# A change to a kernel

A Trainium2 kernel in raw Bass. Each change is traced through the code before it is run; then its result is given, and at the end why.

## The inputs

From the reference program:

~~~python
kernel_name = 'mk_flamingo_gated_d2_seqx_r8_74f243'
~~~

The reference program's inputs, by name, type and shape:

~~~text
x: float32 [32, 128, 128]
ctx_1024: float32 [32, 128, 128]
g_xattn: float32 [2]
g_ffn: float32 [2]
L0_xattn_Wq: float32 [128, 128]
L0_xattn_bq: float32 [128]
L0_xattn_Wk: float32 [128, 128]
L0_xattn_bk: float32 [128]
L0_xattn_Wv: float32 [128, 128]
L0_xattn_bv: float32 [128]
L0_xattn_Wo: float32 [128, 128]
L0_xattn_bo: float32 [128]
L0_ffn_wg1: float32 [128, 32]
L0_ffn_bg1: float32 [32]
L0_ffn_wg2: float32 [32, 40]
L0_ffn_bg2: float32 [40]
L0_ffn_We: float32 [20, 128, 128]
L0_ffn_be: float32 [20, 128]
L1_xattn_Wq: float32 [128, 128]
L1_xattn_bq: float32 [128]
L1_xattn_Wk: float32 [128, 128]
L1_xattn_bk: float32 [128]
L1_xattn_Wv: float32 [128, 128]
L1_xattn_bv: float32 [128]
L1_xattn_Wo: float32 [128, 128]
L1_xattn_bo: float32 [128]
L1_ffn_k0: bool [256, 512]
L1_ffn_k1: bool [512, 512]
L1_ffn_k2: bool [512, 128]
L1_ffn_s0: float32 []
L1_ffn_s1: float32 []
L1_ffn_s2: float32 []
~~~

## The kernel

This version passes the check below. Parts that the changes do not touch are left out, as marked.

~~~python
from contextlib import ExitStack
import numpy as np
import concourse.bass as bass
from concourse import mybir
F32 = mybir.dt.float32
F16 = mybir.dt.float16
BF16 = mybir.dt.bfloat16
U8 = mybir.dt.uint8
I32 = mybir.dt.int32
ALU = mybir.AluOpType
ACT = mybir.ActivationFunctionType
AX = mybir.AxisListType
SEQS, T, D = 32, 128, 128
GB = 4
GROUPS = SEQS // GB
W = GB * T
H, HD = 16, 8
QUADS, PLACES = 4, 4
# ... lines 19 to 22 left out
EQ = 4
# ... lines 24 to 28 left out
EXTRA = 1
NE = 6
NE4 = 8
BUFS = 3
# ... lines 33 to 55 left out
def build(nc, a, out):
    ctx = ExitStack()
    with ctx:
# ... lines 59 to 64 left out
        X = sb("X", [T, SEQS + GB * EXTRA, D])
# ... lines 66 to 69 left out
        rstd = sb("rstd", [T, GB])
        nmean = sb("nmean", [T, GB])
        shift = sb("shift", [T, GB])
        xn = sb("xn", [T, GB, D])
        xnT = sb("xnT", [D, W])
        XN2T = sb("XN2T", [D, GROUPS * W])
        ctxg = [sb(f"ctxg{u}", [D, W]) for u in range(2)]
        QS = [sb(f"QS{u}", [D, 4, W], F16) for u in range(2)]
        KS = [sb(f"KS{u}", [D, 4, W], F16) for u in range(2)]
        Qst = [sb(f"Qst{u}", [128, QUADS, W], F16) for u in range(BUFS)]
        Kst = [sb(f"Kst{u}", [128, QUADS, W], F16) for u in range(BUFS)]
        Vpad = [sb(f"Vpad{u}", [T, GB, VH, 32]) for u in range(BUFS)]
        Eq = [sb(f"Eq{k}", [T, QUADS, T]) for k in range(6)]
        rowmax = sb("rowmax", [T, GB, PLACES, QUADS])
        halfneg = sb("halfneg", [T, GB])
        mparts = sb("mparts", [T, GB, PLACES, 2, QUADS], F16)
        mT = [sb(f"mT{u}", [32, W], F16) for u in range(2)]
        Oraw = sb("Oraw", [128, 2, W])
        Otok = sb("Otok", [T, GB, QUADS, PLACES, HD])
        rden = sb("rden", [T, GB, QUADS, PLACES])
        On = sb("On", [128, 2, W])
        hT = sb("hT", [2 * HID + 1, W])
# ... lines 92 to 96 left out
        WH = [Qst[2][:, k, :] for k in range(4)] + [Kst[2][:, 0, :]]
        WL = [Kst[2][:, k, :] for k in range(1, 4)] + [Qst[0][:, k, :] for k in range(2)]
        XH = [Qst[0][:, 2, :], Kst[0][:, 0, :]]
        XL = [Qst[0][:, 3, :], Kst[0][:, 1, :]]
        EF = [Eq[k][:, :, :].rearrange("d i t -> d (i t)") for k in range(6)]
        SB = [EF[0:2], EF[2:4], EF[4:6], EF[0:2], [Oraw[:, k, :] for k in range(2)]]
        scratch = [XN2T[:, k * W:(k + 1) * W] for k in range(6)]
        zmin, zexp, zmax = ({"q": scratch[2 * k], "k": scratch[2 * k + 1]} for k in range(3))
        den = sb("den", [128, W])
        dens = [den[:, :], On[:, 1, :]]
        E4 = [Eq[k][:, :, :] for k in (2, 3, 4, 5, 0, 1)] + [Oraw[:, k, :].rearrange("s (i t) -> s i t", i=PLACES) for k in range(2)]
        phiQ = [sb(f"phiQ{u}", [128, W]) for u in range(2)]
        phiK = sb("phiK", [T, GB, D])
        Wq0 = sb("Wq0", [D, D]); Wk0 = sb("Wk0", [D, D]); Wv0 = sb("Wv0", [D, D]); Wo0 = sb("Wo0", [D, D])
        Wq1 = sb("Wq1", [D, D]); Wk1 = sb("Wk1", [D, D]); Wv1 = sb("Wv1", [D, D]); Wo1 = sb("Wo1", [D, D])
        cols = sb("cols", [128, 6])
# ... lines 113 to 117 left out
        BEd = sb("BEd", [128, W])
# ... lines 119 to 122 left out
        idf = sb("idf", [128, 128]); idb = sb("idb", [128, 128], BF16); idh = sb("idh", [128, 128], F16)
# ... lines 124 to 127 left out
        iotaI = sb("iotaI", [T, E], I32); rank = sb("rank", [T, E])
        xh, xl = Qst[1][:, 0, :], Qst[1][:, 1, :]
        u0h, u0l, u1h, u1l = (tile[:, :, :] for tile in (Kst[1], Kst[0], Kst[2], Qst[0]))
        M0, M1, PA0, PA1, PB0, PB1, PO0, PO1 = (bank(n) for n in ("M0", "M1", "PA0", "PA1", "PB0", "PB1", "PO0", "PO1"))
        PA, PB, PO = [PA0, PA1, PO1], [PB0, PB1], [PO0, PO1]
        RING = [PB0, PB1, PA0, PA1]
        VBANKS, SBANKS = [(PA0, PA1), (PB0, PB1)], [PO1, PO0]
# ... lines 135 to 141 stand in the diff
                     "t2_ps t2_ready hid_ps hid_ready log_ps lmax lexp gates_done moe_consts "
                     "gt_ps gt_ready bias_ps vec_ps y_mixed act_ps act_mixed mix_add x_high x_low we_scaled we_high we_low x2_ready prep_rest "
                     "t3_ps t3_ready q3_ps q3_min q3_exp q3_max q3_phi q3_hi q3_lo "
                     "v3_ps v3_hi v3_lo k3_ps k3_min k3_exp k3_max k3_phi k3_ready z3_ps vclear "
                     "p4b_even p4b_odd p4_aD p4_cp p4_aP p4_pv p4_den p4_o p4_y x3_ready p4_xb "
                     "t4_ps x4_hi x4_lo l1_ps u0_hi u0_lo l2_ps u1_hi u1_lo l3_ps out_ready out_done").split():
            S[name] = sem(name)
        STACKED = [[sem(f"stacked{u}_quad{q}") for q in range(QUADS)] for u in range(BUFS)]
        PER_QUAD = 16 * 2
        STACKED4 = (GROUPS + 1) // BUFS * PER_QUAD
# ... lines 152 to 157 left out
        def known(n, least):
            return isinstance(n, int) and n < least
# ... lines 160 to 169 left out
        def keys_bank(n):
            return PB0 if n == 0 else M0
        def uses(n):
            return n // BUFS + 1
        def gate_tiles(m):
# ... lines 175 to 177 left out
            one, two, both = (M1[:, 2 * GB * E * r:2 * GB * E * r + width * E].rearrange("t (s e) -> t s e", e=E) for r in range(3))
            return [one, one, two, both, ONE[:, 0:width, :]]
        LAST_MAXIMA = 8 * GROUPS - 8 - LEAD
        def key_banks(pair):
            return (PA0, PA1) if pair > LAST_MAXIMA and pair % 2 else (PB0, PB1)
# ... lines 183 to 189 left out
        def column(src):
            return a[src].rearrange("(p a) -> p a", a=1)
# ... lines 192 to 194 left out
        def _(sp):
            xg = a["x"].rearrange("b t d -> t b d")
            sp.dma_start(X[:, 0:GB, :], xg[:, 0:GB, :]).then_inc(S["x_first"], 16)
            sp.dma_start(ctxg[0][:, :], a["ctxT"][:, 0:W]).then_inc(S["ctx0_in0"], 16)
            sp.dma_start(X[:, GB:2 * GB, :], xg[:, GB:2 * GB, :]).then_inc(S["x_second"], 16)
            sp.dma_start(ctxg[1][:, :], a["ctxT"][:, W:2 * W]).then_inc(S["ctx0_in1"], 16)
            sp.dma_start(gates[:, 0:2], a["g_xattn"].partition_broadcast(128)).then_inc(S["gates_in"], 16)
            sp.dma_start(gates[:, 2:4], a["g_ffn"].partition_broadcast(128)).then_inc(S["gates_in"], 16)
            for j, src in enumerate(("s0", "s1", "s2")):
                sp.dma_start(sc[:, j:j + 1], a[src].partition_broadcast(128)).then_inc(S["gates_in"], 16)
            sp.dma_start(Wo0[:, :], a["WoT0"]).then_inc(S["w_wo"], 16)
            sp.dma_start(bo0[:, :], a["bo0"].partition_broadcast(128)).then_inc(S["w_wo"], 16)
            sp.dma_start(X[:, 2 * GB:SEQS, :], xg[:, 2 * GB:SEQS, :]).then_inc(S["x_rest"], 16)
            def stack(dst, src, u, q):
                sp.dma_start(dst[u][:, q, :], src[32 * q:32 * q + 32, :, :]).then_inc(STACKED[u][q], 16)
            def stack_keys(n):
                sp.wait_ge(S["k_hi"], n + 1)
# ... lines 212 to 237 stand in the diff
            sp.wait_ge(S["ctx0_in1"], 16 * 4)
            sp.wait_ge(S["v_ps"], GROUPS)
            sp.dma_start(ctxg[0][:, :], a["ctxT"][:, 0:W]).then_inc(S["ctx1_in0"], 16)
            sp.dma_start(ctxg[1][:, :], a["ctxT"][:, W:2 * W]).then_inc(S["ctx1_in1"], 16)
            def stack_queries(n, u):
                sp.wait_ge(S["q3_hi"], n + 1)
                sp.wait_ge(S["q3_lo"], n + 1)
                for q in range(QUADS):
                    stack(Qst, QS[u], 1 - u, q)
            def next_ctx(n, u):
                sp.wait_ge(S["k3_ps"], n)
                sp.dma_start(ctxg[1 - u][:, :], group(a["ctxT"], n + 1, W)).then_inc(S[f"ctx1_in{1 - u}"], 16)
            def linear_group(n, g, u, t):
# ... lines 251 to 254 left out
                if not known(n, 2):
                    sp.wait_ge(S["p4_pv"], n * 16 - 16)
                if known(n, 1):
                    stack_queries(n, u)
                sp.wait_ge(S["v3_hi"], n + 1)
                sp.wait_ge(S["v3_lo"], n + 1)
                for q in range(QUADS):
                    stack(Kst, KS[u], 1 - u, q)
# ... lines 263 to 265 left out
            attention_schedule(sp, linear_group)
            sp.wait_ge(S["ctx1_in0"], 16 * 5)
            og = out.rearrange("b t d -> t b d")
            with sp.Fori(0, GROUPS) as n:
                sp.wait_ge(S["out_ready"], n + 1)
                sp.dma_start(og[:, bass.ds(n * GB, GB), :], X[:, bass.ds(n * GB, GB), :]).then_inc(S["out_done"], 16)
            sp.wait_ge(S["out_done"], 16 * GROUPS)
        @block.scalar
        def _(act):
            for j, dst, src, bias, done in ((1, Wk0, "WkT0", "bk0", "w_keys"), (0, Wq0, "WqT0", "bq0", "w_queries"),
                                            (2, Wv0, "WvT0", "bv0", "w_values")):
                act.dma_start(dst[:, :], a[src]).then_inc(S[done], 16)
                act.dma_start(cols[:, j:j + 1], column(bias)).then_inc(S[done], 16)
            scale_q = float(1.0 / np.sqrt(np.float32(HD)))
            def parts_read(u, count):
                for q in range(QUADS):
                    act.wait_ge(STACKED[u][q], count)
            def ln_norm(i, at, read, reads):
                act.wait_ge(S["ln_rstd"], at + 1)
                if reads is not None:
                    act.wait_ge(S[read], reads)
                src = group(X, i)
                for b in range(GB):
                    last = nc.scalar.activation(xn[:, b, :], src[:, b, :], ACT.Identity, bias=shift[:, b:b + 1],
                                                scale=rstd[:, b:b + 1])
                last.then_inc(S["normed"], 1)
            def normalised_t(n, count):
                act.wait_ge(S["xnT_ps"], count)
                if not known(n, 1):
                    act.wait_ge(S["q_ps"], n)
                nc.scalar.copy(xnT[:, :], M0[:, :]).then_inc(S["xnT_ready"], 1)
            def gate_input(n):
                act.wait_ge(S["t2_ps"], n + 1)
                nc.scalar.activation(group(XN2T, n, W), M0[:, :], ACT.Copy, scale=SCALE1).then_inc(S["t2_ready"], 1)
            def gate_gelu(m):
# ... lines 301 to 306 left out
                nc.scalar.activation(hT[0:rows, :], M0[0:rows, :], ACT.Gelu, bias=bg1[0:rows, :],
                                     scale=1 / SCALE1).then_inc(S["hid_ready"], 1)
# ... lines 309 to 313 left out
            def weights_scaled(k):
# ... lines 315 to 317 left out
                nc.scalar.activation(span, span, ACT.Copy, scale=SCALE1).then_inc(S["we_scaled"], 1)
            def weights_high(k):
# ... lines 320 to 322 left out
                nc.scalar.copy(WH[k].rearrange("d (e n) -> d e n", e=EQ), We[:, EQ * k:EQ * k + EQ, :])\
                  .then_inc(S["we_high"], 1)
            def inputs_high(n):
# ... lines 326 to 328 left out
                elif n > 1:
                    act.wait_ge(S["vec_ps"], EQUADS * (n - 1))
                    act.wait_ge(S["act_ps"], 2 * EQUADS * (n - 1))
                nc.scalar.copy(XH[n % 2], group(XN2T, n, W)).then_inc(S["x_high"], 1)
            def gates_by_expert(m):
                act.wait_ge(S["gt_ps"], m + 1)
                if m > 0:
                    act.wait_ge(S["bias_ps"], BATCHES[m][0])
                width = len(BATCHES[m])
                nc.scalar.activation(GTr[:, 0:width, :], (M1 if m else M0)[:, 0:width * T].rearrange("c (j t) -> c j t", j=width),
# ... lines 339 to 348 stand in the diff
                act.wait_ge(S["k_ps"], n + 1)
                nc.scalar.activation(KS[0][:, 0:2, :], keys_bank(n)[:, :].unsqueeze(1).broadcast_to([128, 2, W]),
                                     ACT.Identity, bias=cols[:, 1:2]).then_inc(S["k_hi"], 1)
            def values_by_token(n):
                act.wait_ge(S["v_ps"], n + 1)
                if known(n, BUFS):
                    act.wait_ge(S["vpad_clear"], 1)
                else:
                    act.wait_ge(S["pv_done"], 16 * (n - BUFS + 1))
                vin = M1[:, :].rearrange("t (b c) -> t b c", b=GB)
                vout = Vpad[n % BUFS][:, :, :, :].rearrange("t b h c -> t b (h c)")
                for i in range(PLACES):
                    at = 32 * i + HD * (i % 3)
                    last = nc.scalar.copy(
                        vout.rearrange("t b (q e) -> t b q e", e=D)[:, :, :, at:at + HD],
                        vin.rearrange("t b (q e) -> t b q e", e=32)[:, :, :, HD * i:HD * i + HD])
                last.then_inc(S["v_ready"], 1)
            def maxima_t(n):
                act.wait_ge(S["m_ps"], n + 1)
                if not known(n, 2):
                    act.wait_ge(S[f"m_in{(n - 2) % BUFS}"], uses(n - 2) * 64)
                nc.scalar.copy(mT[n % 2][:, :], M0[0:32, :]).then_inc(S["m_T"], 1)
            def raw_out(n, half):
# ... lines 372 to 374 left out
                nc.scalar.copy(Oraw[:, :, half * (W // 2):(half + 1) * (W // 2)], PO0[:, :].rearrange("c (r w) -> c r w", r=2))\
                  .then_inc(S["o_raw"], 1)
            def normalised_out(n):
# ... lines 378 to 380 left out
                nc.scalar.copy(On[:, 0, :], M1[:, :]).then_inc(S["o_norm"], 1)
            def exponentials(n, pair):
                for c in (2 * pair, 2 * pair + 1):
                    done = n * 16 + c
                    act.wait_ge(S["pb_ps"], done + 1)
                    if done >= NE:
                        act.wait_ge(S["pv_done"], done + 1 - NE)
                    nc.scalar.activation(Eq[c % NE][:, :, :].rearrange("s q t -> s (q t)"), key_banks(8 * n + pair)[c % 2][:, :], ACT.Exp)\
                      .then_inc(S["e_exp"], 1)
# ... lines 390 to 399 stand in the diff
            nc.scalar.activation(tg[:, :], gates[:, :], ACT.Tanh)
            nc.scalar.activation(sg[:, :], sc[:, :], ACT.Sign).then_inc(S["tanh_done"], 1)
            ln_norm(1, 1, "xnT_ps", 1)
            for s in range(SLOTS):
                n, p = divmod(s, 8)
                if p == 0 and n < GROUPS - 1:
                    normalised_t(n + 1, n + 2)
# ... lines 407 to 410 left out
                if p == 2 and n < GROUPS - 1:
                    queries_high(n + 1)
# ... lines 413 to 422 left out
                if p == 6 and n < GROUPS:
                    ln_norm((n + 2) % GROUPS, n + 2, "xnT_ps" if n < GROUPS - 1 else "t2_ps", min(n + 2, GROUPS) if n < GROUPS - 1 else 1)
# ... lines 425 to 434 left out
                if n == GROUPS and p == 4:
                    ln_norm(2, LN2 + 2, "t2_ps", 2)
            raw_out(GROUPS - 1, 1)
            def linear_t(n, count):
# ... lines 439 to 441 left out
                nc.scalar.copy(xnT[:, :], M0[:, :]).then_inc(S["t3_ready"], 1)
            def scaled_products(g, k):
                for i in range(2):
# ... lines 445 to 447 left out
                    elif g > 0 and k == 4:
                        act.wait_ge(S["x2_ready"], g)
                    elif g > 0:
                        act.wait_ge(S["mix_add"], 8 * (g - 1) + (6, 2, 4)[k] + i + 1)
                    for j in range(EQ):
                        last = nc.scalar.activation(SB[k][i][:, j * D:(j + 1) * D], SBANKS[i][:, j * D:(j + 1) * D], ACT.Identity,
                                                    scale=gates_of(g)[:, 2 + i, EQ * k + j:EQ * k + j + 1])
# ... lines 455 to 492 left out
            def lin_q_hi(n, u, t):
                act.wait_ge(S["q3_phi"], n + 1)
                nc.scalar.activation(QS[u][:, 0:3:2, :], phiQ[u][:, :].unsqueeze(1).broadcast_to([128, 2, W]), ACT.Copy,
                                     scale=SCALE1).then_inc(S["q3_hi"], 1)
            def lin_k_exp(n, u, t):
# ... lines 498 to 500 left out
                nc.scalar.activation(zmax["k"], M1[:, :], ACT.Relu).then_inc(S["k3_max"], 1)
# ... lines 502 to 515 left out
            def lin_queries_max(n, u, t):
# ... lines 517 to 519 left out
                nc.scalar.activation(zmax["q"], M1[:, :], ACT.Relu, bias=cols[:, 3:4]).then_inc(S["q3_max"], 1)
            def lin_values_high(n, u, t):
                act.wait_ge(S["v3_ps"], n + 1)
                parts_read(1 - u, STACKED4 if t is None else t * PER_QUAD + (STACKED4 + PER_QUAD))
                nc.scalar.activation(KS[u][:, 0:2, :], M0[:, :].unsqueeze(1).broadcast_to([128, 2, W]),
                                     ACT.Identity, bias=cols[:, 4:5]).then_inc(S["v3_hi"], 1)
# ... lines 526 to 565 left out
            def x_hi(n):
                act.wait_ge(S["t4_ps"], n + 1)
                nc.scalar.copy(xh[:, :], M0[:, :]).then_inc(S["x4_hi"], 1)
            def relu_hi(dst, ready, done, n, chunks=range(FC)):
                for f in chunks:
                    act.wait_ge(S[ready], n * FC + (f + 1))
                    nc.scalar.activation(dst[:, f, :], RING[f][:, :], ACT.Relu).then_inc(S[done], 1)
# ... lines 573 to 587 left out
        def _(pool):
            g_ = nc.gpsimd
            step = Steps(pool, S["pool_step"])
# ... lines 591 to 598 left out
            g_.tensor_copy(idh[:, :], idf[:, :]).then_inc(S["pool_consts"], 1)
# ... lines 600 to 605 left out
            def power(i):
                pool.wait_ge(S["ln_var"], i + 1)
                if not known(i, 1):
                    pool.wait_ge(S["normed"], i)
                g_.tensor_tensor(rstd[:, :], veps[:, :], halfneg[:, :], ALU.pow).then_inc(S["ln_pow"], 1)
                pool.wait_ge(S["ln_pow"], i + 1)
                g_.tensor_tensor(shift[:, :], nmean[:, :], rstd[:, :], ALU.mult).then_inc(S["ln_rstd"], 1)
# ... lines 613 to 615 left out
            last.then_inc(S["kq_const"], 1)
# ... lines 617 to 626 left out
            def xb_add(bias, g, used, ready):
                if not known(g, 1):
                    pool.wait_ge(S[used], g)
                g_.tensor_tensor(XB[:, :, :], group(X, g), bias[:, :].unsqueeze(1).broadcast_to([T, GB, D]), ALU.add)\
                  .then_inc(S[ready], 1)
# ... lines 632 to 639 left out
            def load(dst, src):
                rest.append(pool.dma_start(dst, src).then_inc(S["w_rest"], 16))
# ... lines 642 to 684 left out
            def mix_group(g):
                def inputs_low(n):
                    pool.wait_ge(S["x_high"], n + 1)
                    g_.tensor_tensor(XL[n % 2], group(XN2T, n, W), XH[n % 2], ALU.subtract).then_inc(S["x_low"], 1)
# ... lines 689 to 694 left out
                for k in range(1, EQUADS):
# ... lines 696 to 701 left out
                    for i in range(2):
# ... lines 703 to 705 left out
                        g_.tensor_tensor(SB[k][i], SB[k][i], SB[k - 1][i], ALU.add).then_inc(S["mix_add"], 1)
# ... lines 707 to 711 left out
                g_.tensor_tensor(late, late, Oraw[:, :, 0:D], ALU.add).then_inc(S["x2_ready"], 1)
            def lin_phi_q(n, u, t):
# ... lines 714 to 717 left out
                g_.tensor_tensor(phiQ[u][:, :], zmax["q"], zexp["q"], ALU.add).then_inc(S["q3_phi"], 1)
            def lin_phi_k(n, u, t):
# ... lines 720 to 724 left out
                g_.tensor_tensor(phiK[:, :, :].rearrange("t b d -> t (b d)"), zmax["k"], zexp["k"], ALU.add)\
# ... lines 726 to 749 left out
        def _(dve):
            v = nc.vector
            step = Steps(dve, S["dve_step"])
            def ln_stats(i, at):
                src = group(X, i)
                if not known(at, 1):
                    dve.wait_ge(S["ln_rstd"], at)
                for b in range(GB):
                    last = v.bn_stats(stats[:, b, :], src[:, b, :])
                step(last)
                v.memset(veps[:, :], EPS)
                for b in range(GB):
                    last = v.bn_aggr(mv[:, b, :], stats[:, b, :])
                step(last)
                v.tensor_scalar_mul(nmean[:, :], mv[:, :, 0], -1.0)
                v.tensor_tensor(veps[:, :], veps[:, :], mv[:, :, 1], ALU.add).then_inc(S["ln_var"], 1)
# ... lines 766 to 768 left out
            step(v.reduce_sum(unit[:, :], idf[:, :].rearrange("p (c k) -> p k c", k=ROWS), AX.X))
# ... lines 770 to 772 left out
            step(v.tensor_tensor(ramp[:, 1, :], ramp[:, 1, :], unit[:, :], ALU.mult))
            step(v.reduce_sum(place[:, :], ramp[:, 1, :], AX.X))
            v.tensor_scalar(later_keys[:, :], ramp[:, 0, :], place[:, :], NEG, ALU.is_gt, ALU.mult)
            v.tensor_copy(later_rows[:, :].rearrange("p (c z) -> p c z", z=T + ROWS)[:, :, 0:ROWS - 1],
                           unit[:, 0:ROWS - 1].unsqueeze(1).broadcast_to([T, PLACES, ROWS - 1]))
            for c in range(1, PLACES):
                filled = v.tensor_copy(later_rows[:, c * T:c * T + ROWS * c], unit[:, ROWS - 1:ROWS].broadcast_to([T, ROWS * c]))
# ... lines 780 to 787 stand in the diff
                dve.wait_ge(S["tanh_done"], 1)
                dve.wait_ge(S["w_wo"], W_WO)
                dve.wait_ge(S["bo_ps"], 1)
                v.tensor_scalar_mul(Wo0[:, :], Wo0[:, :], tg[:, 0:1]).then_inc(S["prep_wo"], 1)
                step(v.tensor_tensor(bo0[:, :], bo0[:, :], PO1[:, 0:D], ALU.add))
                v.tensor_scalar_mul(bo0[:, :], bo0[:, :], tg[:, 0:1]).then_inc(S["prep_bo"], 1)
            def prepare_rest():
# ... lines 795 to 801 left out
                step(v.tensor_tensor(bk1[:, :], bk1[:, :], bkcut[:, :], ALU.subtract))
                step(v.tensor_copy(bkcut[:, :], bk1[:, :]))
                v.tensor_copy(BK[32:33, :], bkcut[32:33, :])
                step(v.tensor_tensor(bk1[:, :], bk1[:, :], bkcut[:, :], ALU.subtract))
# ... lines 806 to 809 left out
                step(v.tensor_tensor(w0[:, :], k0[:, 0, :], k0[:, 1, :], ALU.subtract))
                v.tensor_scalar_mul(w0[:, :], w0[:, :], sg[:, 2:3])
                v.tensor_scalar(w1[:, :, :], k1[:, :, :], fac[:, 1:2], fac[:, 2:3], ALU.mult, ALU.subtract)
                v.tensor_scalar(w2[:, :, :], k2[:, :, :], 2.0, -1.0, ALU.mult, ALU.add)
# ... lines 814 to 817 left out
            def by_token(g):
# ... lines 819 to 821 left out
                heads = lambda ps: ps[:, :].rearrange("t (b q r) -> t b q r", b=GB, q=QUADS)
                first, second = heads(M0), heads(M1)
                v.reciprocal(rden[:, :, :, 0:3], first[:, :, :, 24:27])
                step(v.reciprocal(rden[:, :, :, 3], second[:, :, :, 24]))
                for b in range(GB):
                    v.tensor_tensor(Otok[:, b, :, 0:3, :], first[:, b, :, 0:24].rearrange("t q (i e) -> t q i e", i=3),
                                    rden[:, b, :, 0:3].unsqueeze(3).broadcast_to([T, QUADS, 3, HD]), ALU.mult)
                v.tensor_tensor(Otok[:, :, :, 3, :], second[:, :, :, 0:HD],
                                rden[:, :, :, 3].unsqueeze(3).broadcast_to([T, GB, QUADS, HD]), ALU.mult).then_inc(S["o_tok"], 1)
            def queries_low(n):
                dve.wait_ge(S["q_hi"], n + 1)
                v.scalar_tensor_tensor(QS[0][:, 1, :], M1[:, :], cols[:, 5:6], QS[0][:, 0, :], ALU.add, ALU.subtract)\
                 .then_inc(S["q_lo"], 1)
            def keys_low(n):
                dve.wait_ge(S["k_hi"], n + 1)
                v.scalar_tensor_tensor(KS[0][:, 2, :], keys_bank(n)[:, :], cols[:, 1:2], KS[0][:, 0, :], ALU.add, ALU.subtract)\
                 .then_inc(S["k_lo"], 1)
            def maxima(n, pair):
# ... lines 840 to 842 left out
                for j in range(2):
# ... lines 844 to 846 left out
                    v.reduce_max(rowmax[:, b, i, :], PA[c % 3][:, :].rearrange("t (q s) -> t q s", q=QUADS), AX.X)\
# ... lines 848 to 857 left out
            def add_y(g):
                dve.wait_ge(S["xb_ready"], g + 1)
                dve.wait_ge(S["y_ps"], g + 1)
                v.tensor_tensor(group(X, g).rearrange("t b d -> t (b d)"), XB[:, :, :].rearrange("t b d -> t (b d)"),
                                M1[:, :], ALU.add).then_inc(S["x1_ready"], 1)
            flat = "t s e -> t (s e)"
            def gate_stage(m, k):
                width = len(BATCHES[m]) * GB
                most = red[:, 0:width]
                over = most.unsqueeze(2).broadcast_to([T, width, E])
                ranks = rank[:, :].unsqueeze(1).broadcast_to([T, width, E])
                shifted, weights, others, marks, first = gate_tiles(m)
                logits = M1[:, 0:width * E].rearrange("t (s e) -> t s e", e=E)
# ... lines 871 to 873 left out
                def mark_first(one):
                    step(v.reduce_max(most, marks, AX.X))
# ... lines 876 to 878 left out
                if k == 5:
                    dve.wait_ge(S["log_ps"], m + 1)
                    step.later(v.reduce_max(most, logits, AX.X))
                elif k == 6:
                    v.tensor_tensor(shifted, logits, over, ALU.subtract).then_inc(S["lmax"], 1)
                elif k == 8:
                    dve.wait_ge(S["lexp"], m + 1)
                    step(v.reduce_sum(most, weights, AX.X))
                    step.later(v.reciprocal(most, most))
                elif k == 9:
                    step(v.tensor_tensor(weights, weights, over, ALU.mult))
                    step.later(v.reduce_max(most, weights, AX.X))
                elif k == 10:
                    mark_max(weights)
                elif k == 11:
                    mark_first(first)
                elif k == 12:
                    step(v.scalar_tensor_tensor(others.rearrange(flat), first.rearrange(flat), -2.0, weights.rearrange(flat),
                                                ALU.mult, ALU.add))
                    step.later(v.reduce_max(most, others, AX.X))
                elif k == 13:
                    mark_max(others)
                elif k == 14:
                    mark_first(marks)
                elif k == 15:
                    step(v.tensor_tensor(first, first, marks, ALU.add))
# ... lines 905 to 915 left out
            def weights_low(k):
                dve.wait_ge(S["we_high"], k + 1)
                if k == 3:
                    dve.wait_ge(S["pb_ps"], (GROUPS - 1) * 16)
                v.tensor_tensor(WL[k].rearrange("d (e n) -> d e n", e=EQ), We[:, EQ * k:EQ * k + EQ, :],
                                WH[k].rearrange("d (e n) -> d e n", e=EQ), ALU.subtract).then_inc(S["we_low"], 1)
            def inputs_low(n):
# ... lines 923 to 929 stand in the diff
                if p == 0 and 1 <= n <= GROUPS:
                    maxima_split(n - 1)
                if p == 6 and 2 <= n:
                    by_token(n - 2)
                if s == 2:
                    dve.wait_ge(S["x_rest"], 16)
                if p == 2 and n < GROUPS:
                    ln_stats((n + 2) % GROUPS, n + 2)
                if n < GROUPS:
                    maxima(n, p)
                if p == 0 and 3 <= n:
                    add_y(n - 3)
                if p == 2 and n < GROUPS - 1:
                    queries_low(n + 1)
# ... lines 944 to 954 left out
                if n == GROUPS and p == 2:
                    ln_stats(2, LN2 + 2)
# ... lines 957 to 963 left out
            def add_bias(g):
                dve.wait_ge(S["bias_ps"], g + 1)
                mix.settle()
                x = group(X, g).rearrange("t b d -> t (b d)")
                mix.later(v.tensor_tensor(x, x, M0[:, :], ALU.add))
            def mix_pair(g, k):
                dve.wait_ge(S["vec_ps"], EQUADS * g + k + 1)
                for j in range(EQ):
                    for b, ps in enumerate(VBANKS[(EQUADS * g + k) % 2]):
                        if k == 2 and j == 0:
                            mix.settle()
                        elif mix.n > 1:
                            mix.behind(1)
                        x = X[:, g * GB + b, :]
                        mix.later(v.scalar_tensor_tensor(x, ps[:, j * D:(j + 1) * D], gates_of(g)[:, b, EQ * k + j:EQ * k + j + 1],
                                                         x, ALU.mult, ALU.add))
# ... lines 980 to 1013 left out
            def x_lo(n):
                dve.wait_ge(S["x4_hi"], n + 1)
                v.tensor_tensor(xl[:, :], M0[:, :], xh[:, :], ALU.subtract).then_inc(S["x4_lo"], 1)
            def add_y4(g):
                dve.wait_ge(S["p4_xb"], g + 1)
                dve.wait_ge(S["p4_y"], g + 1)
                v.tensor_tensor(group(X, g).rearrange("t b d -> t (b d)"), XB[:, :, :].rearrange("t b d -> t (b d)"),
                                M1[:, :], ALU.add).then_inc(S["x3_ready"], 1)
            def denominators(g, u):
                dve.wait_ge(S["z3_ps"], g + 1)
                v.tensor_tensor(dens[u], phiQ[u][:, :], M0[:, :], ALU.mult).then_inc(S["p4_den"], 1)
# ... lines 1025 to 1034 left out
            def lin_queries_min(n, u, t):
# ... lines 1036 to 1038 left out
                v.tensor_scalar(zmin["q"], M1[:, :], cols[:, 3:4], 0.0, ALU.add, ALU.min).then_inc(S["q3_min"], 1)
# ... lines 1040 to 1043 left out
            def lin_keys_min(n, u, t):
# ... lines 1045 to 1047 left out
                v.tensor_scalar_min(zmin["k"], M1[:, :], 0.0).then_inc(S["k3_min"], 1)
# ... lines 1049 to 1101 left out
            def relu_lo(dst, hi, hi_done, done, n, chunks=range(FC)):
                for f in chunks:
                    dve.wait_ge(S[hi_done], n * FC + (f + 1))
                    v.scalar_tensor_tensor(dst[:, f, :], RING[f][:, :], 0.0, hi[:, f, :], ALU.max, ALU.subtract)\
                     .then_inc(S[done], 1)
            relu_lo(u0l, u0h, "u0_hi", "u0_lo", 0)
            add_y4(GROUPS - 1)
            def mlp_out(n):
                dve.wait_ge(S["l3_ps"], n + 1)
                x = group(X, n).rearrange("t b d -> t (b d)")
                v.scalar_tensor_tensor(x, M1[:, :], fac[:, 0:1], x, ALU.mult, ALU.add).then_inc(S["out_ready"], 1)
# ... lines 1113 to 1128 left out
        def _(pe):
            mm = nc.tensor.matmul
            def transposes(dst, src, done):
                for b in range(GB):
                    last = nc.tensor.transpose(dst[:, b * T:(b + 1) * T], src[:, b, :], idf[:, :])
                last.then_inc(S[done], 1)
            def cols_of(b):
                return slice(b * T, (b + 1) * T)
            pe.wait_ge(S["pool_consts"], 1)
            def project_by_token(u, wv, done):
                for b in range(GB):
                    last = mm(M1[:, cols_of(b)], ctxg[u][:, cols_of(b)], wv[:, :], start=True, stop=True)
                last.then_inc(S[done], 1)
            def place_scores(u, p):
                b, first = p // 2, 2 * (p % 2)
                for q in range(QUADS):
                    for j, done in enumerate(("p4b_even", "p4b_odd")):
# ... lines 1146 to 1148 left out
                        if q == QUADS - 1:
                            last.then_inc(S[done], 1)
            def turn(u_of_n, t, j_static):
                return j_static + 1 if t is None else t + u_of_n
            def transposed(n, free, frees, at, done):
                pe.wait_ge(S["normed"], n + (at + 1))
# ... lines 1155 to 1157 left out
            def gate_transposes(n):
                pe.wait_ge(S["normed"], n + (LN2 + 1))
                if known(n, 1):
                    pe.wait_ge(S["k_hi"], GROUPS)
                    pe.wait_ge(S["k_lo"], GROUPS)
# ... lines 1163 to 1170 left out
            def gate_hidden(m):
# ... lines 1172 to 1175 left out
                elif known(m, 2):
# ... lines 1177 to 1179 left out
                for j, n in enumerate(BATCHES[m]):
                    last = mm(M0[HID * j:HID * j + HID, :], wg1[:, :], group(XN2T, n, W), start=True, stop=True,
                              tile_position=(0, HID * j))
                last.then_inc(S["hid_ps"], 1)
            def gate_logits(m):
# ... lines 1185 to 1188 left out
                elif known(m, 2):
# ... lines 1190 to 1193 left out
                for b in range(GB):
                    last = mm(M1[:, 0:width * GB * E].rearrange("t (j b e) -> t j b e", j=width, b=GB)[:, :, b, :], hT[:, cols_of(b)],
                              wg2[:, 0:width, :], start=True, stop=True)
                last.then_inc(S["log_ps"], 1)
            def transpose_gates(m):
# ... lines 1199 to 1201 left out
                for j, n in enumerate(BATCHES[m]):
                    last = nc.tensor.transpose((M1 if m else M0)[:, j * T:(j + 1) * T], gates_of(n).rearrange("t b e -> t (b e)"),
                                               idf[:, :])
                last.then_inc(S["gt_ps"], 1)
            PAIRS_BEHIND = 2
            def masked(n, pair):
# ... lines 1208 to 1213 left out
                for c in range(PLACES):
                    for j in range(2):
                        i = 2 * (pair % 2) + j
                        rows = slice(ROWS * i, ROWS * i + ROWS)
                        mm(PA[(first + j) % 3][:, :].rearrange("t (q s) -> t q s", q=QUADS)[:, :, ROWS * c:ROWS * c + ROWS],
                           later_rows[rows, c * T:c * T + T], later_keys[rows, :].unsqueeze(1).broadcast_to([ROWS, QUADS, ROWS]),
                           start=c == 0, stop=False, tile_position=(rows.start, 0))
            def maxima_score(n, pair, q, j):
                u, b, i = n % BUFS, pair // 2, 2 * (pair % 2) + j
                rows = slice(ROWS * i, ROWS * i + ROWS)
                last = mm(PA[(n * 16 + 2 * pair + j) % 3][:, q * T:(q + 1) * T], Qst[u][rows, q, cols_of(b)], Kst[u][rows, q, cols_of(b)],
                          start=False, stop=q == QUADS - 1, tile_position=(rows.start, 0))
                if q == QUADS - 1:
                    last.then_inc(S["pa_ps"], 1)
            def key_score(n, pair, q, j):
                u, b, i = n % BUFS, pair // 2, 2 * (1 - pair % 2) + j
                rows = slice(ROWS * i, ROWS * i + ROWS)
                last = mm(key_banks(8 * n + pair)[j][:, q * T:(q + 1) * T], Kst[u][rows, q, cols_of(b)], Qst[u][rows, q, cols_of(b)],
                          start=True, stop=True, tile_position=(rows.start, 0))
# ... lines 1233 to 1239 stand in the diff
                    if keys[1] == 0:
                        pe.wait_ge(S[f"m_in{keys[0] % BUFS}"], uses(keys[0]) * 64)
                    at = keys[0] * 8 + keys[1]
                    if at == LAST_MAXIMA + 1:
                        pe.wait_ge(S["pa_free"], GROUPS * 16)
                    if at > LAST_MAXIMA + 1:
                        pe.wait_ge(S["e_exp"], 2 * at - 2)
                    elif at >= 1:
                        pe.wait_ge(S["e_exp"], 2 * at)
                for q in range(QUADS):
                    for j in range(2):
                        if maxima:
                            maxima_score(*maxima, q, j)
                        if keys:
                            key_score(*keys, q, j)
            def weigh_values(n, pair):
                b, place = pair // 2, (pair // 2) % 2
                if pair == 0:
                    pe.wait_ge(S["v_ready"], n + 1)
                if pair % 4 == 0 and (n or pair):
                    pe.wait_ge(S["o_raw"], 2 * n + pair // 4)
                for j in range(2):
                    c, i = 2 * pair + j, 2 * (1 - pair % 2) + j
                    pe.wait_ge(S["e_masked"], n * 16 + c + 1)
                    for q in range(QUADS):
                        last = mm(PO0[32 * q:32 * q + 32, cols_of(2 * (i // 3) + place)], Vpad[n % BUFS][:, b, PLACES * q + i, :],
                                  Eq[c % NE][:, q, :], start=i == 2, stop=i == 1, tile_position=(0, 32 * q))
# ... lines 1267 to 1276 stand in the diff
            def keys(n):
                if n:
                    pe.wait_ge(S["xnT_ready"], n + 1)
                pe.wait_ge(S[f"ctx0_in{n % 2}"], 16 * (n // 2 + 1))
                if not known(n, 2):
                    pe.wait_ge(S["m_T"], n - 1)
                mm(keys_bank(n)[:, :], Wk0[:, :], ctxg[n % 2][:, :], start=True, stop=True).then_inc(S["k_ps"], 1)
            def values(n):
                if n == 0:
                    pe.wait_ge(S["w_values"], W_OWN)
                if n < GROUPS - 1:
                    pe.wait_ge(S["q_hi"], n + 2)
                    pe.wait_ge(S["q_lo"], n + 2)
# ... lines 1290 to 1292 left out
            def next_normalised(n):
                pe.wait_ge(S["normed"], n + 1)
                pe.wait_ge(S["k_hi"], n)
                pe.wait_ge(S["k_lo"], n)
                if not known(n, 4):
                    pe.wait_ge(S["o_tok"], n - 3)
                transposes(M0, xn, "xnT_ps")
            def maxima_turned(n):
                pe.wait_ge(S["m_split"], n + 1)
                if n + 2 < GROUPS:
                    pe.wait_ge(S["xnT_ready"], n + 3)
                else:
                    pe.wait_ge(S["t2_ready"], n + 3 - GROUPS)
                for b in range(GB):
                    last = mm(M0[0:32, cols_of(b)], mparts[:, b, :, :, :].rearrange("t i r q -> t (i r q)"), idh[:, :],
                              start=True, stop=True)
                last.then_inc(S["m_ps"], 1)
            def out_by_token(n):
                pe.wait_ge(S["o_raw"], 2 * n + 2)
                if n + 3 < GROUPS:
                    pe.wait_ge(S["k_hi"], n + 4)
                    pe.wait_ge(S["k_lo"], n + 4)
# ... lines 1315 to 1322 left out
                if n + 2 < GROUPS:
                    pe.wait_ge(S["v_ready"], n + 3)
                else:
                    pe.wait_ge(S["x1_ready"], n)
                for part, dst in enumerate((M0, M1)):
                    for b in range(GB):
                        last = nc.tensor.transpose(dst[:, cols_of(b)], Oraw[:, part, cols_of(b)], idf[:, :])
                    last.then_inc(S["ot_ps"], 1)
            def out_by_feature(n):
                pe.wait_ge(S["o_tok"], n + 1)
                for b in range(GB):
                    last = nc.tensor.transpose(M1[:, cols_of(b)], Otok[:, b, :, :, :].rearrange("t q i e -> t (q i e)"), idf[:, :])
                last.then_inc(S["on_ps"], 1)
            def project_out(n):
                pe.wait_ge(S["o_norm"], n + 1)
                if known(n, 1):
                    pe.wait_ge(S["prep_wo"], 1)
                for b in range(GB):
                    last = mm(M1[:, cols_of(b)], On[:, 0, cols_of(b)], Wo0[:, :], start=True, stop=True)
# ... lines 1342 to 1350 stand in the diff
            for s in range(SLOTS + 1):
                n, p = divmod(s, 8)
                if p == 0 and n < GROUPS - 1:
                    next_normalised(n + 1)
                if p == 0 and n in (GROUPS - 1, GROUPS, GROUPS + 1):
                    gate_transposes(n - (GROUPS - 1))
                if p == 1 and 1 <= n <= GROUPS:
                    maxima_turned(n - 1)
                if p == 2 and n < GROUPS - 1:
                    queries(n + 1)
# ... lines 1361 to 1379 left out
            def products(g, k, b, ps):
                own = XH[g % 2][:, cols_of(b)]
                mm(ps[:, :], own, WH[k], start=True, stop=False)
                mm(ps[:, :], own, WL[k], start=False, stop=False)
                return mm(ps[:, :], XL[g % 2][:, cols_of(b)], WH[k], start=False, stop=True)
            def for_vector(g, k):
# ... lines 1386 to 1390 left out
                for b, ps in enumerate(VBANKS[d % 2]):
                    last = products(g, k, b, ps)
# ... lines 1393 to 1398 left out
            def weighted_bias(g):
# ... lines 1400 to 1404 left out
                mm(M0[:, :], GTr[:, g - BATCHES[batch_of(g)][0], :], BEd[:, :], start=True, stop=True).then_inc(S["bias_ps"], 1)
            def mix_group(g):
# ... lines 1407 to 1410 left out
                if g == GROUPS - 2:
                    pe.wait_ge(S["normed"], LN3 + 1)
# ... lines 1413 to 1442 left out
            def lin_queries(n, u, t):
# ... lines 1444 to 1449 left out
                mm(M1[:, :], Wq1[:, :], xnT[:, :], start=True, stop=True).then_inc(S["q3_ps"], 1)
            def lin_values(n, u, t):
# ... lines 1452 to 1454 left out
                mm(M0[:, :], Wv1[:, :], ctxg[u][:, :], start=True, stop=True).then_inc(S["v3_ps"], 1)
# ... lines 1456 to 1470 left out
            def lin_next_transposed(n, u, t):
                pe.wait_ge(S["normed"], n + (LN3 + 1))
                pe.wait_ge(S["p4_den"], n)
                transposes(M0, xn, "t3_ps")
            def linear_group(n, g, u, t):
                ug = 1 - u
                jg = (1 if known(g, 1) else GROUPS // 2) if t is None else (t + 1 if u == 0 else t + 2)
                def scores(p):
                    if p == 0:
                        for q in range(QUADS):
                            pe.wait_ge(STACKED[u][q], jg * PER_QUAD + STACKED4)
# ... lines 1482 to 1499 left out
                for p in range(8):
# ... lines 1501 to 1516 left out
                    if p == 6 and n is None:
                        pe.wait_ge(S["normed"], LN4 + 1)
# ... lines 1519 to 1545 left out
            def mlp_first(n):
                pe.wait_ge(S["x4_lo"], n + 1)
                for f in range(FC):
# ... lines 1549 to 1552 left out
                    mm(RING[f][:, :], w0[:, cols_f], xl[:, :], start=False, stop=True).then_inc(S["l1_ps"], 1)
# ... lines 1554 to 1613 left out
~~~

## The check

Each version is built for the chip and then run in the instruction-level simulator with its race detector on. The run must end, and the outputs must be finite and agree with the reference within bounds. A version can fail by a data race, a semaphore race, a deadlock, NaN or inf, wrong values, a read of memory that it has not written, or a refusal by the build. The simulator fills memory that was never written with NaN and refuses most reads of bytes that still belong to an earlier tile.

## Change 1, to the kernel above

~~~diff
--- before.py
+++ after.py
@@ -135,7 +135,7 @@
         S = {}
         for name in ("x_first x_second x_rest w_keys w_queries w_values w_rest w_wo gates_in "
                      "pool_consts mask_consts vpad_clear kq_const eps_const prep_q prep_wo prep_bo tanh_done bv_rep bo_ps "
-                     "ctx0_in0 ctx0_in1 ctx1_in0 ctx1_in1 ln_var ln_pow ln_rstd normed dve_step pool_step "
+                     "ctx0_in0 ctx0_in1 ctx1_in0 ctx1_in1 ln_var ln_pow ln_rstd normed half_normed half_turned half_xnT half_q_ps half_q_hi half_q_lo half_stacked dve_step pool_step "
                      "xnT_ps xnT_ready q_ps q_hi q_lo k_ps k_hi k_lo v_ps v_ready "
                      "pa_ps pa_free m_split m_ps m_T m_in0 m_in1 m_in2 "
                      "pb_ps e_exp e_masked pv_done o_raw ot_ps o_tok on_ps o_norm y_ps x1_ready xb_ready "
@@ -212,26 +212,41 @@
                 sp.wait_ge(S["k_lo"], n + 1)
                 for q in range(QUADS):
                     stack(Kst, KS[0], n % BUFS, q)
-            for n in range(-1, GROUPS + 1):
+            def stack_half(dst, src, h, q, done):
+                cols_h = slice(h * (W // 2), (h + 1) * (W // 2))
+                sp.dma_start(dst[0][:, q, cols_h], src[32 * q:32 * q + 32, :, cols_h]).then_inc(done, 16)
+            def stack_first():
+                sp.wait_ge(S["kq_const"], 1)
+                sp.wait_ge(S["k_hi"], 1)
+                sp.wait_ge(S["k_lo"], 1)
+                for q in range(QUADS):
+                    stack_half(Kst, KS[0], 0, q, S["half_stacked"])
+                sp.wait_ge(S["half_q_hi"], 1)
+                sp.wait_ge(S["half_q_lo"], 1)
+                for q in range(QUADS):
+                    stack_half(Qst, QS[0], 0, q, S["half_stacked"])
+                for q in range(QUADS):
+                    stack_half(Kst, KS[0], 1, q, STACKED[0][q])
+                sp.wait_ge(S["q_hi"], 1)
+                sp.wait_ge(S["q_lo"], 1)
+                for q in range(QUADS):
+                    stack_half(Qst, QS[0], 1, q, STACKED[0][q])
+            stack_first()
+            for n in range(GROUPS + 1):
                 if n >= 1:
                     sp.wait_ge(S["m_T"], n)
                     for i in range(PLACES):
                         sp.dma_start(Qst[(n - 1) % BUFS][32 * i + 3:32 * i + 8:4, :, :], mT[(n - 1) % 2][8 * i:8 * i + 8, :])\
                           .then_inc(S[f"m_in{(n - 1) % BUFS}"], 16)
                 if n + 1 < GROUPS:
-                    if n < 0:
-                        sp.wait_ge(S["kq_const"], 1)
                     if n >= 2:
                         sp.wait_ge(S["pb_ps"], 16 * (n - 1))
-                    if n < 0:
-                        stack_keys(0)
                     sp.wait_ge(S["q_hi"], n + 2)
                     sp.wait_ge(S["q_lo"], n + 2)
                     for q in range(QUADS):
                         stack(Qst, QS[0], (n + 1) % BUFS, q)
-                    if n >= 0:
-                        stack_keys(n + 1)
-                if n >= 0 and n + 2 < GROUPS:
+                    stack_keys(n + 1)
+                if n + 2 < GROUPS:
                     sp.wait_ge(S["v_ps"], n + 1)
                     sp.dma_start(ctxg[n % 2][:, :], group(a["ctxT"], n + 2, W)).then_inc(S[f"ctx0_in{n % 2}"], 16)
             sp.wait_ge(S["ctx0_in0"], 16 * 4)
@@ -339,10 +354,9 @@
                                      ACT.Copy, scale=SCALE1 * SCALE1).then_inc(S["gt_ready"], 1)
             def queries_high(n):
                 act.wait_ge(S["q_ps"], n + 1)
-                if known(n, 1):
-                    act.wait_ge(S["prep_q"], 1)
-                else:
-                    parts_read((n - 1) % BUFS, uses(n - 1) * PER_QUAD)
+                if known(n, 2):
+                    act.wait_ge(S["half_stacked"], 128)
+                parts_read((n - 1) % BUFS, uses(n - 1) * PER_QUAD)
                 nc.scalar.activation(QS[0][:, 0:3:2, :], M1[:, :].unsqueeze(1).broadcast_to([128, 2, W]),
                                      ACT.Identity, bias=cols[:, 5:6]).then_inc(S["q_hi"], 1)
             def keys_high(n):
@@ -390,10 +404,23 @@
             act.wait_ge(S["w_queries"], W_OWN)
             nc.scalar.activation(Wq0[:, :], Wq0[:, :], ACT.Copy, scale=scale_q)
             nc.scalar.activation(cols[:, 5:6], cols[:, 0:1], ACT.Copy, scale=scale_q).then_inc(S["prep_q"], 1)
-            ln_norm(0, 0, None, None)
+            first_halves = ((slice(0, W // 2), "half_normed", "half_turned", "half_xnT", "half_q_ps", "half_q_hi", M0, M1),
+                            (slice(W // 2, W), "normed", "xnT_ps", "xnT_ready", "q_ps", "q_hi", PO0, PB0))
             keys_high(0)
-            normalised_t(0, 1)
-            queries_high(0)
+            act.wait_ge(S["ln_rstd"], 1)
+            for h, (_, normed, *_) in enumerate(first_halves):
+                for b in range(2 * h, 2 * h + 2):
+                    last = nc.scalar.activation(xn[:, b, :], X[:, b, :], ACT.Identity, bias=shift[:, b:b + 1],
+                                                scale=rstd[:, b:b + 1])
+                last.then_inc(S[normed], 1)
+            for cols_h, _, turned, ready, _, _, ps, _ in first_halves:
+                act.wait_ge(S[turned], 1)
+                nc.scalar.copy(xnT[:, cols_h], ps[:, cols_h]).then_inc(S[ready], 1)
+            act.wait_ge(S["prep_q"], 1)
+            for cols_h, _, _, _, projected, high, _, ps in first_halves:
+                act.wait_ge(S[projected], 1)
+                nc.scalar.activation(QS[0][:, 0:3:2, cols_h], ps[:, cols_h].unsqueeze(1).broadcast_to([128, 2, W // 2]),
+                                     ACT.Identity, bias=cols[:, 5:6]).then_inc(S[high], 1)
             act.wait_ge(S["w_values"], W_OWN)
             nc.scalar.copy(bvrep[:, :], cols[:, 2:3].broadcast_to([D, T])).then_inc(S["bv_rep"], 1)
             act.wait_ge(S["gates_in"], 80)
@@ -780,8 +807,6 @@
             filled.then_inc(S["mask_consts"], 1)
             dve.wait_ge(S["x_first"], 16)
             ln_stats(0, 0)
-            dve.wait_ge(S["x_second"], 16)
-            ln_stats(1, 1)
             def prepare_output():
                 v.memset(X[:, SEQS:SEQS + GB, :], 0.0)
                 v.memset(BEd[:, :], 0.0)
@@ -923,7 +948,12 @@
                 dve.wait_ge(S["x_high"], n + 1)
                 v.tensor_tensor(XL[n % 2], group(XN2T, n, W), XH[n % 2], ALU.subtract).then_inc(S["x_low"], 1)
             keys_low(0)
-            queries_low(0)
+            dve.wait_ge(S["x_second"], 16)
+            ln_stats(1, 1)
+            for cols_h, high, low, ps in ((slice(0, W // 2), "half_q_hi", "half_q_lo", M1), (slice(W // 2, W), "q_hi", "q_lo", PB0)):
+                dve.wait_ge(S[high], 1)
+                v.scalar_tensor_tensor(QS[0][:, 1, cols_h], ps[:, cols_h], cols[:, 5:6], QS[0][:, 0, cols_h], ALU.add, ALU.subtract)\
+                 .then_inc(S[low], 1)
             prepare_output()
             for s in range(SLOTS):
                 n, p = divmod(s, 8)
@@ -1233,7 +1263,9 @@
                 if q == QUADS - 1:
                     last.then_inc(S["pb_ps"], 1)
             def slot_scores(maxima, keys):
-                if maxima and maxima[1] == 0:
+                if maxima == (0, 0):
+                    pe.wait_ge(S["half_stacked"], 128)
+                if maxima and maxima in ((0, 4), *((g, 0) for g in range(1, GROUPS))):
                     for q in range(QUADS):
                         pe.wait_ge(STACKED[maxima[0] % BUFS][q], uses(maxima[0]) * PER_QUAD)
                 if keys:
@@ -1267,10 +1299,9 @@
                     last.then_inc(S["pv_done"], 1)
             def queries(n):
                 pe.wait_ge(S["xnT_ready"], n + 1)
-                if known(n, 1):
-                    pe.wait_ge(S["prep_q"], 1)
-                elif known(n, 4):
-                    pe.wait_ge(S["v_ready"], n - 1)
+                if known(n, 4):
+                    if n > 1:
+                        pe.wait_ge(S["v_ready"], n - 1)
                 else:
                     pe.wait_ge(S["x1_ready"], n - 3)
                 mm(M1[:, :], Wq0[:, :], xnT[:, :], start=True, stop=True).then_inc(S["q_ps"], 1)
@@ -1342,9 +1373,15 @@
                 last.then_inc(S["y_ps"], 1)
             pe.wait_ge(S["w_keys"], W_OWN)
             keys(0)
-            pe.wait_ge(S["normed"], 1)
-            transposes(M0, xn, "xnT_ps")
-            queries(0)
+            for h, normed, turned, ps in ((0, "half_normed", "half_turned", M0), (1, "normed", "xnT_ps", PO0)):
+                pe.wait_ge(S[normed], 1)
+                for b in range(2 * h, 2 * h + 2):
+                    last = nc.tensor.transpose(ps[:, cols_of(b)], xn[:, b, :], idf[:, :])
+                last.then_inc(S[turned], 1)
+            pe.wait_ge(S["prep_q"], 1)
+            for cols_h, ready, projected, ps in ((slice(0, W // 2), "half_xnT", "half_q_ps", M1), (slice(W // 2, W), "xnT_ready", "q_ps", PB0)):
+                pe.wait_ge(S[ready], 1)
+                mm(ps[:, cols_h], Wq0[:, :], xnT[:, cols_h], start=True, stop=True).then_inc(S[projected], 1)
             pe.wait_ge(S["w_wo"], W_WO)
             pe.wait_ge(S["bv_rep"], 1)
             mm(PO1[:, 0:D], bvrep[:, :], Wo0[:, :], start=True, stop=True).then_inc(S["bo_ps"], 1)
~~~

### Trace

1. The hunks, in order.
- Semaphore list: adds `half_normed half_turned half_xnT half_q_ps half_q_hi half_q_lo half_stacked`.
- SP: group 0's stacking of Kst[0] and Qst[0] becomes 16 half-width DMAs in `stack_first`. The loop then starts at n = 0.
- ACT `queries_high`: the n = 0 case goes, and n = 1 also waits `half_stacked` for 128.
- ACT prologue: `keys_high(0)` comes first, then norm, xnT copy and query copy in halves, over M0/PO0 and M1/PB0.
- DVE: `ln_stats(1, 1)` moves behind `keys_low(0)`, and the query low parts run in halves from M1 and PB0.
- PE `slot_scores`: (0,0) waits `half_stacked`, and (0,4) and each (g,0) wait STACKED.
- PE `queries`: the n = 0 case goes.
- PE prologue: half transposes into M0 and PO0, half projections into M1 and PB0.

2. Stacking counts. The first Kst and Qst halves give 8 DMAs × 16 = 128 on `half_stacked`, and every wait on it asks for the full 128. The second halves give STACKED[0][q] 16 + 16 = 32 = PER_QUAD, so `uses(0) * PER_QUAD` = 32 still means complete. Later uses add 32 each, so STACKED4 is unaffected. Each DMA moves 32·4·256 elements into 128·256, which are equal counts.

3. Does each score read columns that have landed? Pairs 0 to 3 of group 0 use b = 0, 1, which are columns 0:256, covered by 128 on `half_stacked`. Pair 4 has b = 2, columns 256:384, and `(0, 4)` is in the tuple that waits STACKED[0] for 32. Groups 1 to 7 wait at pair 0. The key scores for group 0 come after `m_in0`, which follows all its maxima. This closes.

4. Reuse of QS[0] and KS[0] by group 1. `queries_high(1)` waits `half_stacked` 128 and then `parts_read(0, 32)`, so all 16 DMA reads have ended. The shown part of `keys_high(1)` waits only `k_ps`, but the 32 per quad includes both the key and the query DMA, and 128 covers the first key halves. Its exact place in the slot loop is in left-out lines.

5. SP loop. At n = 0 it waits `q_hi` 2 and stacks Qst[1], then the keys with `k_hi` 2, then issues the context DMA after `v_ps` 1. The old n = −1 trip did `kq_const`, keys 0, queries 0, and `stack_first` holds the same waits. Its `q_hi` and `q_lo` waits are for 1, incremented by the second halves; `half_q_hi` and `half_q_lo` by the first. No cycle appears: the half DMAs need only ACT and DVE prologue work.

6. Layer-norm state. ACT writes xn[0:2] with `half_normed` and xn[2:4] with `normed` = 1. Pool's power(1) waits `normed` 1, so rstd and shift have been read by all four activations. `ln_norm(1, 1, "xnT_ps", 1)` overwrites xn after `xnT_ps` 1, which PE raises after the PO0 transposes, later in program order than the M0 ones; matmuls complete in program order according to the Trainium skill's TensorE page. `normalised_t(1, 2)` waits `q_ps` 1, raised by the second projection, so xnT is free.

7. DVE order. `ln_stats(1, 1)` now follows `keys_low(0)`, which waits `k_hi` 1. ACT raises that before it waits `ln_rstd`, and PE's `keys(0)` needs only weights, context and `pool_consts`. ACT needs `ln_rstd` 2 only after its prologue. No deadlock.

8. M0, PO0 and M1. ACT copies M0's first half while PE transposes into PO0, a different bank. The next M0 writer, `next_normalised(1)`, waits `normed` 2, which ACT raises after both copies. M1's first half is read by ACT and then by DVE behind `half_q_hi`. The next M1 writer is `queries(1)` in slot 2, where the n > 1 guard removes only a trivial wait for 0. PE passed `half_stacked` 128 at maxima (0,0), and SP issued those query DMAs only after `half_q_lo` 1. That orders the DVE read, if the left-out slot body puts (0,0) before it as its number suggests.

9. PB0, the new use. `keys_bank(0)` is PB0, so `keys(0)` writes all 512 columns there. Its readers are `keys_high(0)` on ACT and `keys_low(0)` on DVE:
`v.scalar_tensor_tensor(KS[0][:, 2, :], keys_bank(n)[:, :], ...)`, behind `dve.wait_ge(S["k_hi"], n + 1)`.
The new PE line writes PB0[:, 256:512]: `mm(ps[:, cols_h], Wq0[:, :], xnT[:, cols_h], start=True, stop=True)`. Is that write held behind both reads?

10. The ACT side: PE waits `xnT_ready` 1, raised by the ACT copy from PO0. `keys_high(0)` is earlier in ACT's strict FIFO, so that read is ordered.

11. The DVE side: PE's waits before the write are `pool_consts`, `w_keys`, `ctx0_in0`, `half_normed`, `normed`, `prep_q`, `half_xnT` and `xnT_ready`. None is `k_lo`. Followed backwards, the ACT increments depend on `k_ps`, `ln_rstd` 1, `half_turned`, `xnT_ps` and `w_queries`. `ln_rstd` 1 comes from Pool behind `ln_var` 1, which DVE raises in `ln_stats(0, 0)`, earlier than `keys_low(0)`. So no path starts at or after the DVE read. `k_lo` 1 reaches SP in `stack_first`, and PE learns of it only through `half_stacked` in the slots, after the write.

12. Does the rest of the prologue hold it in some other way? The removed `queries(0)` wrote M1, so `k_lo` was not needed there. PE's prologue lines are printed without a gap from `pe.wait_ge(S["w_keys"], W_OWN)` to the projections. The key path is now read by DVE from the very columns that the second query projection replaces. In time, the read probably ends first, since ACT still does four activations and two copies, but nothing enforces this. The same pair also shares bank and quadrants, and the Trainium skill's PSUM page says a TensorE write beside a VectorE read there is a collision, to be guarded by a semaphore.

13. Remaining places. DVE's and ACT's second-half reads of PB0 follow `q_ps` and `q_hi`. Key scores into PB0 come after STACKED[0] at (0,4), whose query DMAs wait `q_lo` 1, so those are ordered. `cols[:, 5:6]` is written before `prep_q` on ACT and reaches DVE through `half_q_hi`.

14. Weighing. Counts, shapes, halves and bank rotation hold. One pair of accesses stays unordered on every schedule: the DVE `keys_low(0)` read of PB0 columns 256:512 and the PE query projection into the same columns. The forecast is a data race reported on PB0. Wrong values are less likely, because the usual timing puts the read first. A pass would need the detector to judge by timing alone.

Verdict before the run: it fails with a data race (chance of passing: 10 in 100).

### Result

The version failed with a data race.

~~~text
PsumBankConflict: PSUM bank conflict (core 0): PE WRITE(PB0) and the earlier DVE READ(PB0) both use PSUM bank 4, partitions 0-31, and nothing orders them: the earlier instruction is DVE instruction #25 and engine PE is only synchronized with DVE instructions through #24.
Prior Instruction I-3104 : DVE TensorScalarPtr wait:S[k_hi]>=1 out=[dt.float16@KS0_set+1024:[[2048, 128], [1, 512]]] in=[dt.float32@PB0_set:[[512, 128], [1, 512]], dt.float32@cols_set+1:[[6, 128], [1, 1]], dt.float16@KS0_set:[[2048, 128], [1, 512]]] op0=AluOpType.add reverse0=False op1=AluOpType.subtract reverse1=False apply_transpose=False is_tensor_scalar_addr=False is_scalar_tensor_tensor=True is_tensor_tensor_scan=False negate_second_output=False  update:S[k_lo]++1
Current Instruction I-5348 :  PE Matmult wait:S[xnT_ready]>=1 out=[dt.float32@PB0_set+256:[[512, 128], [1, 256]]] in=[dt.float32@xnT_set+256:[[512, 128], [1, 256]], dt.float32@Wq0_set:[[128, 128], [1, 128]]] start_tensor_calc=True stop_tensor_calc=True tile_size=(128, 128) tile_position=(0, 0)  update:S[q_ps]++1
~~~

## Trying a fix

Step 11 found this. DVE #25, the prior instruction, is `keys_low(0)` reading PB0; PE's matmul into `PB0_set+256` waits only `xnT_ready`, which proves DVE progress through #24. The repair makes that projection wait for `k_lo` 1, without holding the M1 half.

~~~diff
--- before.py
+++ after.py
@@ -1382,4 +1382,6 @@
             for cols_h, ready, projected, ps in ((slice(0, W // 2), "half_xnT", "half_q_ps", M1), (slice(W // 2, W), "xnT_ready", "q_ps", PB0)):
                 pe.wait_ge(S[ready], 1)
+                if projected == "q_ps":
+                    pe.wait_ge(S["k_lo"], 1)
                 mm(ps[:, cols_h], Wq0[:, :], xnT[:, cols_h], start=True, stop=True).then_inc(S[projected], 1)
             pe.wait_ge(S["w_wo"], W_WO)
~~~

`k_lo` 1 is raised by the very read in the message, so the PB0 write now follows it. That read needs only `k_hi`, which rests on `keys(0)`, earlier on PE, so no cycle arises. Later `k_lo` increments come in DVE order and leave the count sound. The remaining risk is a hidden second fault, most likely over M1 or the stacked halves, where left-out slot lines fix the order. Chance of passing: 86 in 100.

The patched version passed the check.

The pass confirms that PE's added wait for `k_lo` 1 orders the PB0 write behind the DVE read; the patched version was not run on a chip. It cures the fault and keeps all of change 1. It gives up any overlap of that read with the second projection. "That read needs only `k_hi`" is too narrow: it also stands behind `dve.wait_ge(S["x_first"], 16)` and `ln_stats(0, 0)`. No cycle follows.

## Why change 1 failed

Two engines that use one PSUM bank and quadrant need an ordering: the message and the Trainium skill's PSUM page give the rule. In the old code `queries(0)` wrote M1, so no query projection touched PB0 there. On a chip the PSUM page makes an actual overlap a `PSUM_COLLISION` with wrong data; the order would likely often hold by timing, but nothing ensures it (not run).

The trace in hindsight. The forecast was right, and steps 9 and 11 decided it. One sentence of step 11 is false: PE does not learn of `k_lo` 1 only through `half_stacked`. In slot 0 `next_normalised(1)` also waits for it directly, with `pe.wait_ge(S["k_lo"], n)`. That wait too stands after the PB0 write, so the finding holds.

Step 4 is incomplete but says so; it, step 8 (place of maxima (0,0)) and part of step 13 rest on the left-out slot body. Step 12's timing remark is a guess that the result does not test. The failing run stopped at this conflict; the patched version, which adds only the wait for `k_lo`, settles the doubts on counts and halves for the simulator. Step 5's last sentence is too narrow: the half DMAs also wait `kq_const`, which Pool raises, and the ACT halves they wait for need PE's transposes and projections. No cycle follows from this, as the patched version shows.

To carry over. When a change gives a PSUM bank a new writer, list every access by another engine, read or write, to that bank in a quadrant they share, whatever its columns. Each must be ordered against the new write. For an access that comes before, find a wait on the writer's queue, ahead of the write, that rests on the end of that access, directly or through other engines; a wait that covers one reader need not cover the other.
